# A change to a kernel

A Trainium2 kernel in Tile for eight cores. Each change is traced through the code before it is run; then its result is given, and at the end why.

## The inputs

From the reference program:

~~~python
kernel_name = 'mk_xattn_seq_d2_seqx_r4_f786ad'
~~~

The reference program's inputs, by name, type and shape, before any split over the cores:

~~~text
x: bfloat16 [16, 112, 256]
ctx_768: bfloat16 [16, 375, 192]
L0_xattn_Wq1: bfloat16 [256, 1024]
L0_xattn_Wk1: bfloat16 [256, 1024]
L0_xattn_Wv1: bfloat16 [256, 1024]
L0_xattn_Wo1: bfloat16 [1024, 256]
L0_xattn_bo1: bfloat16 [256]
L0_xattn_Wq2: bfloat16 [256, 1024]
L0_xattn_Wk2: bfloat16 [192, 1024]
L0_xattn_Wv2: bfloat16 [192, 1024]
L0_xattn_Wo2: bfloat16 [1024, 256]
L0_xattn_bo2: bfloat16 [256]
L0_xattn_Wp: bfloat16 [256, 2048]
L0_xattn_bp: bfloat16 [2048]
L0_xattn_Wf: bfloat16 [1024, 256]
L0_xattn_bf: bfloat16 [256]
L0_xattn_g1: bfloat16 [256]
L0_xattn_b1: bfloat16 [256]
L0_xattn_g2: bfloat16 [256]
L0_xattn_b2: bfloat16 [256]
L0_xattn_g3: bfloat16 [256]
L0_xattn_b3: bfloat16 [256]
L1_xattn_Wq: bfloat16 [256, 256]
L1_xattn_bq: bfloat16 [256]
L1_xattn_Wk: bfloat16 [192, 256]
L1_xattn_bk: bfloat16 [256]
L1_xattn_Wv: bfloat16 [192, 256]
L1_xattn_bv: bfloat16 [256]
L1_xattn_Wo: bfloat16 [256, 256]
L1_xattn_bo: bfloat16 [256]
L1_xattn_ln_g: bfloat16 [256]
L1_xattn_ln_b: bfloat16 [256]
L1_xattn_W1: bfloat16 [256, 1024]
L1_xattn_b1: bfloat16 [1024]
L1_xattn_W2: bfloat16 [1024, 256]
L1_xattn_b2: bfloat16 [256]
~~~

## The kernel

This version passes the check below.

~~~python
import contextlib
from concourse import bass, mybir
from concourse.masks import make_identity
BF = mybir.dt.bfloat16
F32 = mybir.dt.float32
I32 = mybir.dt.int32
AF = mybir.ActivationFunctionType
OP = mybir.AluOpType
ACT = mybir.EngineType.Activation
POOL = mybir.EngineType.Pool
DVE = mybir.EngineType.DVE
PE = mybir.EngineType.PE
PSUM = bass.MemoryType.PSUM
NB = 2
T = 112
KT = 125
NH = 16
EPS = 1e-5
LO, HI = 1e-25, 1e25
def input_shard_spec():
    ax = ("core_a", "core_b", "hbm")
    return {"x": (ax, None, None), "ctx_768": (ax, None, None)}
def weave(*lists):
    items = []
    for n, l in enumerate(lists):
        for i, f in enumerate(l):
            items.append(((i + 0.5) / len(l), n, i, f))
    for it in sorted(items, key=lambda t: t[:3]):
        it[3]()
def run(*fs):
    for f in fs:
        if isinstance(f, (list, tuple)):
            run(*f)
        else:
            f()
def kernel(tc, ins, outs):
    nc = tc.nc
    out = outs[0]
    W = lambda l, n: ins["L%d_xattn_%s" % (l, n)]
    with contextlib.ExitStack() as es:
        wp = es.enter_context(tc.sbuf_pool(name="w", bufs=1))
        kp = es.enter_context(tc.sbuf_pool(name="work", bufs=2))
        psS = es.enter_context(tc.tile_pool(name="psS", bufs=2, space=PSUM))
        psV = es.enter_context(tc.tile_pool(name="psV", bufs=2, space=PSUM))
        psM = es.enter_context(tc.tile_pool(name="psM", bufs=2, space=PSUM))
        x_bf = wp.tile([T, NB, 256], BF, name="x_bf")
        nc.sync.dma_start(out=x_bf[:], in_=ins["x"].rearrange("b t f -> t b f"))
        ctx = wp.tile([KT, NB, 3, 192], BF, name="ctx")
        nc.sync.dma_start(out=ctx[:], in_=ins["ctx_768"].rearrange("b (k p) f -> p b k f", p=KT))
        rowsA = wp.tile([8, 128], BF, name="rowsA")
        for i, n in enumerate(("g1", "b1", "g2", "b2")):
            nc.sync.dma_start(out=rowsA[2 * i:2 * i + 2, :], in_=W(0, n).rearrange("(c p) -> c p", p=128))
        def loadw(l, n):
            w = W(l, n)
            kk, m = w.shape
            if kk == 192:
                t = wp.tile([128, 2, m], BF, name="w%d%s" % (l, n))
                for f in range(2):
                    nc.sync.dma_start(out=t[:, f, :], in_=w[64 * f:64 * f + 128, :])
                return t
            t = wp.tile([128, kk // 128, m], BF, name="w%d%s" % (l, n))
            nc.sync.dma_start(out=t[:], in_=w.rearrange("(k p) m -> p k m", p=128))
            return t
        wk2 = loadw(0, "Wk2")
        wq1 = loadw(0, "Wq1")
        wk1 = loadw(0, "Wk1")
        wv1 = loadw(0, "Wv1")
        wv2 = loadw(0, "Wv2")
        wo1 = loadw(0, "Wo1")
        wq2 = loadw(0, "Wq2")
        wo2 = loadw(0, "Wo2")
        lwk = loadw(1, "Wk")
        lwv = loadw(1, "Wv")
        wpp = loadw(0, "Wp")
        wf = loadw(0, "Wf")
        lwq = loadw(1, "Wq")
        lwo = loadw(1, "Wo")
        lw1 = loadw(1, "W1")
        lw2 = loadw(1, "W2")
        mhalf = wp.tile([128, 2], F32, name="mhalf")
        nc.vector.memset(mhalf[:], -0.5)
        warm = wp.tile([128, 2], F32, name="warm")
        nc.scalar.activation(warm[:], mhalf[:], AF.Exp)
        ident = wp.tile([128, 128], BF, name="ident")
        make_identity(nc, ident[:])
        mask = wp.tile([128, 2, T], BF, name="mask")
        iot = wp.tile([128, 1], I32, name="iot")
        nc.gpsimd.iota(iot[:], pattern=[[0, 1]], base=0, channel_multiplier=1)
        def make_mask():
            modd_i = wp.tile([128, 1], I32, name="modd_i")
            nc.vector.tensor_scalar(modd_i[:], iot[:], 4, 1, OP.logical_shift_right, OP.bitwise_and)
            modd = wp.tile([128, 1], F32, name="modd")
            nc.vector.tensor_copy(modd[:], modd_i[:])
            nc.vector.memset(mask[:], 1.0)
            nc.vector.tensor_scalar(mask[:, 1, :], mask[:, 1, :], modd[:], None, OP.mult)
            nc.vector.tensor_tensor(out=mask[:, 0, :], in0=mask[:, 0, :], in1=mask[:, 1, :], op=OP.subtract)
        later = [("bp", 0, 16), ("bq", 1, 2), ("bk", 1, 2), ("b1", 1, 8), ("g3", 0, 2), ("b3", 0, 2),
                 ("ln_g", 1, 2), ("ln_b", 1, 2), ("bv", 1, 2)]
        rows = wp.tile([128, 128], BF, name="rows")
        zer = wp.tile([128, 512], BF, name="zer")
        nc.vector.memset(zer[:].bitcast(F32), 0.0)
        nc.vector.memset(rows[:].bitcast(F32), 0.0)
        col = {("g1", 0): 0, ("b1", 0): 2, ("g2", 0): 4, ("b2", 0): 6}
        r = 0
        for n, l, c in later:
            col[(n, l)] = 8 + r
            r += c
        def load_rows():
            for n, l, c in later:
                r = col[(n, l)] - 8
                nc.gpsimd.dma_start(out=rows[r:r + c, :], in_=W(l, n).rearrange("(c p) -> c p", p=128))
        nrow = r
        vcol = wp.tile([128, 8 + nrow], F32, name="vcol")
        def vc(n, l, i):
            c = col[(n, l)] + i
            return vcol[:, c:c + 1]
        def vcolA():
            pt = psM.tile([128, 8], BF, name="mm")
            nc.tensor.transpose(pt[:], rowsA[:], ident[:8, :8])
            nc.vector.tensor_copy(vcol[:, 0:8], pt[:])
        def vcolB():
            pt = psM.tile([128, 128], BF, name="mm")
            nc.tensor.transpose(pt[:], rows[:], ident[:])
            nc.vector.tensor_copy(vcol[:, 8:8 + nrow], pt[:, 0:nrow])
        def bias_mm(ps, n, l, i, cnt, cols, start):
            c = col[(n, l)] + i - 8
            nc.tensor.matmul(ps, rows[:], ident[:, c:c + cnt].unsqueeze(2).broadcast_to([128, cnt, cols]), start=start, stop=False, skip_group_check=True)
        ctxT = wp.tile([128, 2, NB, 384], BF, name="ctxT")
        nc.vector.memset(ctxT[0:64, 1, :, :].rearrange("p b s -> p (b s)").bitcast(F32), 0.0)
        nc.vector.memset(ctxT[:, 0, :, 375:384], 0.0)
        nc.vector.memset(ctxT[64:128, 1, :, 375:384], 0.0)
        k1 = [wp.tile([128, 8, 128], BF, name="k1_%d" % b) for b in range(NB)]
        PB = [wp.tile([128, 3, NH, 128], BF, name="P%d" % b) for b in range(NB)]
        Vs1 = [wp.tile([T, NH, 65], BF, name="Vs1_%d" % b) for b in range(NB)]
        Vs2 = wp.tile([KT, NB, 3, NH, 65], BF, name="Vs2")
        Vs3 = wp.tile([KT, NB, 3, NH, 17], BF, name="Vs3")
        for b in range(NB):
            nc.vector.memset(k1[b][:, :, T:128], 0.0)
            nc.vector.memset(Vs1[b][:, :, 64:65], 1.0)
        for b in range(NB):
            nc.vector.memset(PB[b][:, 0, :, T:128], 0.0)
        for b in range(NB):
            nc.vector.memset(PB[b][:, 1:3, :, T:128].rearrange("p a b c -> p (a b) c"), 0.0)
        nc.vector.memset(Vs2[:, :, :, :, 64:65].rearrange("p a k b c -> p (a k b) c"), 1.0)
        nc.vector.memset(Vs3[:, :, :, :, 16:17].rearrange("p a k b c -> p (a k b) c"), 1.0)
        bc = {}
        def bcasts():
            for l, n in ((0, "bo1"), (0, "bo2"), (0, "bf"), (1, "bo"), (1, "b2")):
                t = wp.tile([T, 256], BF, name="bc%d%s" % (l, n))
                nc.gpsimd.dma_start(out=t[:], in_=W(l, n)[:].unsqueeze(0).broadcast_to([T, 256]))
                bc[(l, n)] = t
        def evac(o, i, eng):
            if eng == "v":
                nc.vector.tensor_copy(o, i)
            else:
                nc.scalar.copy(o, i)
        def ctx_T(b, f):
            pa = psM.tile([128, 3, 128], BF, name="mm")
            for k in range(3):
                nc.tensor.transpose(pa[:, k, :KT], ctx[:, b, k, f * 64:f * 64 + 128], ident[:KT, :KT])
            lo = 64 * f
            evac(ctxT[lo:, f, b, 0:375].rearrange("p (k t) -> p k t", k=3), pa[lo:, :, :KT], "av"[f])
        K2 = wp.tile([128, 8, NB, 384], BF, name="K2")
        K3 = wp.tile([128, 2, NB, 384], BF, name="K3")
        def k_proj2(m, eng):
            ps = psS.tile([128, 2, 512], F32, name="s")
            for f in range(2):
                for b in range(NB):
                    nc.tensor.matmul(ps[:, b, 0:384], wk2[:, f, m * 128:(m + 1) * 128], ctxT[:, f, b, :], start=(f == 0), stop=(f == 1))
            evac(K2[:, m, :, :], ps[:, :, 0:384], eng)
        def k_half2(b, m):
            ps = psM.tile([128, 384], F32, name="mm")
            for f in range(2):
                nc.tensor.matmul(ps[:], wk2[:, f, m * 128:(m + 1) * 128], ctxT[:, f, b, :], start=(f == 0), stop=(f == 1))
            evac(K2[:, m, b, :], ps[:], "v")
        def k_proj3(b, m):
            ps = psM.tile([128, 384], F32, name="mm")
            bias_mm(ps[:].unsqueeze(1), "bk", 1, m, 1, 384, True)
            for f in range(2):
                nc.tensor.matmul(ps[:], lwk[:, f, m * 128:(m + 1) * 128], ctxT[:, f, b, :], start=False, stop=(f == 1), skip_group_check=True)
            evac(K3[:, m, b, :], ps[:], "av"[b])
        def v_half2(b, k, n):
            ps = psM.tile([128, 512], F32, name="mm")
            for f in range(2):
                nc.tensor.matmul(ps[:], ctxT[:, f, b, k * KT:k * KT + 128], wv2[:, f, n * 512:(n + 1) * 512], start=(f == 0), stop=(f == 1))
            evac(Vs2[:, b, k, n * 8:n * 8 + 8, 0:64], ps[:KT, :].rearrange("p (h d) -> p h d", h=8), "v")
        def v_proj2(b, k, eng):
            ps = psS.tile([128, 2, 512], F32, name="s")
            for f in range(2):
                for n in range(2):
                    nc.tensor.matmul(ps[:, n, :], ctxT[:, f, b, k * KT:k * KT + 128], wv2[:, f, n * 512:(n + 1) * 512], start=(f == 0), stop=(f == 1))
            evac(Vs2[:, b, k, :, 0:64], ps[:KT, :, :].rearrange("p n (h d) -> p (n h) d", h=8), eng)
        def v_proj3(b, k, eng):
            ps = psV.tile([128, 256], F32, name="pv")
            for f in range(2):
                nc.tensor.matmul(ps[:], ctxT[:, f, b, k * KT:k * KT + 128], lwv[:, f, :], start=(f == 0), stop=(f == 1))
            evac(Vs3[:, b, k, :, 0:16], ps[:KT, :].rearrange("p (h d) -> p h d", h=NH), eng)
        rdens = wp.tile([T, 3, NB, NH], F32, name="rdens")
        fin = [wp.tile([T, 256], BF, name="fin%d" % b) for b in range(NB)]
        every = [wp.tile([T, 8, 256], BF, name="every%d" % b) for b in range(NB)]
        ones = wp.tile([T, 128], BF, name="ones")
        nc.vector.memset(ones[:], 1.0)
        cnt_i = wp.tile([1, 1], I32, name="cnt_i")
        NR = 3 * NB * NH
        ok = wp.tile([T, NR], BF, name="ok")
        okn = wp.tile([T, NH + 1], BF, name="okn")
        okb = wp.tile([T, 1], BF, name="okb")
        def in_range(dst, c0, c1):
            rd = rdens[:].rearrange("p l b h -> p (l b h)")[:, c0:c1]
            nc.vector.tensor_scalar(dst, rd, LO, None, OP.is_ge)
            nc.vector.scalar_tensor_tensor(dst, rd, HI, dst, OP.is_le, OP.mult)
        def check_dens0():
            in_range(ok[:, 0:NR - NH], 0, NR - NH)
            with nc.allow_low_precision("counts up to 96 are exact in bf16"):
                nc.vector.tensor_reduce(out=okn[:, NH:NH + 1], in_=ok[:, 0:NR - NH], op=OP.add, axis=mybir.AxisListType.X)
        def check_dens():
            in_range(okn[:, 0:NH], NR - NH, NR)
            with nc.allow_low_precision("counts up to 96 are exact in bf16"):
                nc.vector.tensor_reduce(out=okb[:], in_=okn[:], op=OP.add, axis=mybir.AxisListType.X)
            pc = psV.tile([128, 1], F32, name="pv")
            nc.tensor.matmul(pc[:], ones[:], okb[:], start=True, stop=True)
            nc.vector.tensor_copy(cnt_i[:], pc[0:1, :])
        def chain(b, kp, bt, guard=False):
            S = {}
            st = {}
            def ln_stat(src):
                s6 = kp.tile([T, 6], F32, name="st" + bt)
                mv = kp.tile([T, 2], F32, name="mv" + bt)
                rs = kp.tile([T, 1], F32, name="rs" + bt)
                nc.vector.bn_stats(s6[:], src)
                nc.vector.bn_aggr(mv[:], s6[:])
                nc.vector.tensor_scalar_add(mv[:, 1:2], mv[:, 1:2], EPS)
                nc.gpsimd.tensor_tensor(out=rs[:], in0=mv[:, 1:2], in1=mhalf[:T, 0:1], op=OP.pow)
                st["ln"] = (src, mv, rs)
            def ln_norm():
                src, mv, rs = st["ln"]
                st["xn"] = kp.tile([T, 256], BF, name="xn" + bt)
                nc.vector.tensor_scalar(st["xn"][:], src, mv[:, 0:1], rs[:], OP.subtract, OP.mult)
            def transp(xn, g=None, bb=None):
                pt = psM.tile([128, 2, T], BF, name="mm")
                dst = kp.tile([128, 2, T], BF, name="xT" + bt)
                for k in range(2):
                    nc.tensor.transpose(pt[:, k, :], xn[:, k * 128:(k + 1) * 128], ident[:T, :T])
                if g is None:
                    evac(dst[:], pt[:], "v")
                else:
                    for k in range(2):
                        nc.vector.tensor_scalar(dst[:, k, :], pt[:, k, :], vc(g[0], g[1], k), vc(bb[0], bb[1], k), OP.mult, OP.add)
                return dst
            def o_proj(OT, w, nk, res, dst):
                ps = psM.tile([T, 256], F32, name="mm")
                for k in range(nk):
                    st["mm"] = nc.tensor.matmul(ps[:], OT[:, k, :], w[:, k, :], start=(k == 0), stop=(k == nk - 1))
                nc.vector.tensor_tensor(out=dst, in0=ps[:], in1=res, op=OP.add)
                return ps
            def resb(src, bias, tag):
                t = kp.tile([T, 256], F32, name="rb" + tag + bt, bufs=1)
                nc.gpsimd.tensor_tensor(out=t[:], in0=src, in1=bias[:], op=OP.add)
                return t
            P = PB[b]
            def proj_step(w, dst, m, eng):
                def f():
                    ps = psM.tile([128, 4, T], F32, name="mm")
                    xT = st["xT"]
                    for j in range(4):
                        for k in range(2):
                            nc.tensor.matmul(ps[:, j, :], w[:, k, (m + j) * 128:(m + j + 1) * 128], xT[:, k, :], start=(k == 0), stop=(k == 1))
                    evac(dst()[:, m:m + 4, 0:T], ps[:], eng)
                return f
            def row_max(heads):
                mx = kp.tile([T, NH], F32, name="mx" + bt)
                for grp in heads:
                    ps = psS.tile([128, 2, 512], F32, name="s")
                    for h, j, l, r, pos in grp:
                        kw = {"tile_position": pos} if pos else {}
                        n = r.shape[1]
                        nc.tensor.matmul(ps[:T, j, 0:n], l, r, start=True, stop=True, **kw)
                    for h, j, l, r, pos in grp:
                        nc.vector.tensor_reduce(out=mx[:, h:h + 1], in_=ps[:T, j, 0:r.shape[1]], op=OP.max, axis=mybir.AxisListType.X)
                mneg = kp.tile([T, 128], BF, name="mneg" + bt)
                nc.vector.memset(mneg[:], 0.0)
                nc.vector.tensor_scalar(mneg[:, 0:NH], mx[:], -1.0, None, OP.mult)
                pt = psM.tile([128, T], BF, name="mm")
                nc.tensor.transpose(pt[:], mneg[:], ident[:T, :T])
                mT = kp.tile([128, T], BF, name="mT" + bt)
                nc.vector.tensor_copy(mT[:], pt[:])
                st["mT"] = mT
            def sub_max(o, h, stop):
                nc.tensor.matmul(o, ident[:, h:h + 1].broadcast_to([128, 128]), st["mT"][:], start=False, stop=stop, skip_group_check=True)
            def max64(kslice, nk, kt_n):
                def f():
                    kf = lambda m: K2[:, m, b, 0:KT * 3] if kt_n == 3 else k1[b][:, m, 0:T]
                    row_max([[(2 * m + j, j, st["q"][j * 64:(j + 1) * 64, m, :], kf(m)[j * 64:(j + 1) * 64, :], None) for j in range(2)]
                             for m in range(8)])
                return f
            def exp_steps(kslice, nk, kt_n):
                def step(k, hf):
                    def f():
                        qT = st["q"]
                        ps = psS.tile([128, 2, 512], F32, name="s")
                        for i in range(4):
                            m = hf * 4 + i
                            for j in range(2):
                                st["mm"] = nc.tensor.matmul(ps[:, j, i * T:(i + 1) * T], kslice(m, k)[j * 64:(j + 1) * 64, :],
                                                 qT[j * 64:(j + 1) * 64, m, :], start=(i == 0), stop=(i == 3 and not guard), skip_group_check=True)
                        if guard:
                            for i in range(4):
                                for j in range(2):
                                    sub_max(ps[:, j, i * T:(i + 1) * T], 2 * (hf * 4 + i) + j, i == 3)
                        nc.scalar.activation(P[:nk, k, hf * 8:hf * 8 + 8, 0:T].rearrange("p (j i) q -> p j i q", j=2),
                                             ps[:nk, :, 0:4 * T].rearrange("p j (i q) -> p j i q", i=4), AF.Exp, scale=0.125)
                    return f
                return ([max64(kslice, nk, kt_n)] if guard else []) + [step(k, hf) for hf in range(2) for k in range(kt_n)]
            def pv_steps(li, nk, kt_n, V, engs):
                def mm(g):
                    def f():
                        if g == 0:
                            st["OT"] = kp.tile([128, 8, T], BF, name="OT" + bt, bufs=1)
                        pv = psV.tile([128, 4, 65], F32, name="pv")
                        for i in range(4):
                            m, j = 2 * g + i // 2, i % 2
                            slot = (m // 4) * 8 + j * 4 + m % 4
                            for k in range(kt_n):
                                nc.tensor.matmul(pv[:, i, :], P[:nk, k, slot, :], V(k, 2 * m + j), start=(k == 0), stop=(k == kt_n - 1))
                        rc = rdens[:, li, b, g * 4:g * 4 + 4]
                        nc.vector.reciprocal(rc, pv[:T, :, 64])
                        O = kp.tile([T, 4, 64], BF, name="O" + bt)
                        nc.vector.tensor_tensor(out=O[:], in0=pv[:T, :, 0:64], in1=rc.unsqueeze(2).broadcast_to([T, 4, 64]), op=OP.mult)
                        st["O%d" % g] = O
                    return f
                def tr(g):
                    def f():
                        O = st["O%d" % g]
                        pt = psM.tile([128, 2, T], BF, name="mm")
                        for i in range(2):
                            nc.tensor.transpose(pt[:, i, :], O[:, 2 * i:2 * i + 2, :].rearrange("p a d -> p (a d)"), ident[:T, :T])
                        evac(st["OT"][:, g * 2:g * 2 + 2, :], pt[:], engs[g])
                    return f
                return [mm(0), mm(1), tr(0), mm(2), tr(1), mm(3), tr(2), tr(3)]
            def ln1():
                ln_stat(x_bf[:, b, :])
                ln_norm()
            def xt1():
                st["xT"] = transp(st["xn"], ("g1", 0), ("b1", 0))
                st["q"] = kp.tile([128, 8, T], BF, name="q" + bt)
            def v1(n):
                def f():
                    ps = psM.tile([T, 512], F32, name="mm")
                    for k in range(2):
                        nc.tensor.matmul(ps[:], st["xT"][:, k, :], wv1[:, k, n * 512:(n + 1) * 512], start=(k == 0), stop=(k == 1))
                    evac(Vs1[b][:, n * 8:n * 8 + 8, 0:64], ps[:].rearrange("p (h d) -> p h d", h=8), "av"[n])
                return f
            S["ln1"] = [ln1]
            S["xt1"] = [xt1]
            S["qk1"] = [proj_step(wq1, lambda: st["q"], 0, "a"), proj_step(wq1, lambda: st["q"], 4, "v"),
                        proj_step(wk1, lambda: k1[b], 0, "a"), proj_step(wk1, lambda: k1[b], 4, "v")]
            S["v1"] = [v1(0), v1(1)]
            S["exp1"] = exp_steps(lambda m, k: k1[b][:, m, :], T, 1)
            S["pv1"] = pv_steps(0, T, 1, lambda k, h: Vs1[b][:, h, :], "avav")
            def wo_1():
                st["rb"] = resb(x_bf[:, b, :], bc[(0, "bo1")], "1")
                st["x1"] = kp.tile([T, 256], F32, name="x1" + bt, bufs=1)
                o_proj(st["OT"], wo1, 8, st["rb"][:], st["x1"][:])
                ln_stat(st["x1"][:])
            def ln2():
                st["rb"] = resb(st["x1"][:], bc[(0, "bo2")], "2")
                st["xT"] = transp(st["xn"], ("g2", 0), ("b2", 0))
                st["q"] = kp.tile([128, 8, T], BF, name="q" + bt)
            S["wo1"] = [wo_1, ln_norm, ln2]
            S["q2"] = [proj_step(wq2, lambda: st["q"], 0, "a"), proj_step(wq2, lambda: st["q"], 4, "v")]
            S["exp2"] = exp_steps(lambda m, k: K2[:, m, b, k * KT:k * KT + 128], KT, 3)
            S["pv2"] = pv_steps(1, KT, 3, lambda k, h: Vs2[:, b, k, h, :], "vvvv")
            def wo_2():
                st["x2"] = kp.tile([T, 256], F32, name="x2" + bt, bufs=1)
                o_proj(st["OT"], wo2, 8, st["rb"][:], st["x2"][:])
                ln_stat(st["x2"][:])
            def ln3():
                st["rb"] = resb(st["x2"][:], bc[(0, "bf")], "3")
                st["xT"] = transp(st["xn"], ("g3", 0), ("b3", 0))
                st["hT"] = kp.tile([128, 8, T], BF, name="hT" + bt, bufs=1)
            S["wo2"] = [wo_2, ln_norm, ln3]
            def glu(m):
                def f():
                    ps = psS.tile([128, 2, 512], F32, name="s")
                    xT = st["xT"]
                    for j in (1, 0):
                        o = ps[:, j, 0:4 * T].rearrange("p (i t) -> p i t", i=4)
                        bias_mm(o, "bp", 0, 8 * j + m, 4, T, True)
                        for i in range(4):
                            c = (m + i + 8 * j) * 128
                            for k in range(2):
                                st["mm"] = nc.tensor.matmul(o[:, i, :], wpp[:, k, c:c + 128], xT[:, k, :], start=False, stop=(k == 1 and i == 3), skip_group_check=True)
                    gt = kp.tile([128, 4 * T], BF, name="gt" + bt)
                    nc.scalar.activation(gt[:], ps[:, 1, 0:4 * T], AF.Gelu)
                    nc.vector.tensor_tensor(out=st["hT"][:, m:m + 4, :].rearrange("p i t -> p (i t)"), in0=ps[:, 0, 0:4 * T], in1=gt[:], op=OP.mult)
                return f
            S["glu"] = [glu(0), glu(4)]
            def wff():
                st["x3"] = kp.tile([T, 256], F32, name="x3" + bt, bufs=1)
                st["xn"] = kp.tile([T, 256], BF, name="xn" + bt)
                st["ps3"] = o_proj(st["hT"], wf, 8, st["rb"][:], st["xn"][:])
            def xt3():
                ps = st["ps3"]
                st["xT"] = transp(st["xn"])
            def x3f():
                ps = st["ps3"]
                nc.vector.tensor_tensor(out=st["x3"][:], in0=ps[:], in1=st["rb"][:], op=OP.add)
            def rb4():
                rb = resb(st["x3"][:], bc[(1, "b2")], "4")
                nc.gpsimd.tensor_tensor(out=rb[:], in0=rb[:], in1=bc[(1, "bo")][:], op=OP.add)
                st["rb"] = rb
            def q3():
                qab = kp.tile([128, 2, 2, T], BF, name="qab" + bt, bufs=1)
                ps = psM.tile([128, 2, T], F32, name="mm")
                for m in range(2):
                    for k in range(2):
                        nc.tensor.matmul(ps[:, m, :], lwq[:, k, m * 128:(m + 1) * 128], st["xT"][:, k, :], start=(k == 0), stop=(k == 1))
                for m in range(2):
                    nc.vector.scalar_tensor_tensor(qab[:, m, :, :], ps[:, m, :].unsqueeze(1).broadcast_to([128, 2, T]), vc("bq", 1, m), mask[:], OP.add, OP.mult)
                st["qab"] = qab
            S["wf"] = [wff, xt3, q3, x3f]
            S["rb4"] = [rb4]
            def exp3(k, u):
                def f():
                    ps = psS.tile([128, 2, 512], F32, name="s")
                    for m in range(2):
                        for j in range(2):
                            r = 2 * u + j
                            st["mm"] = nc.tensor.matmul(ps[:, j, m * 224:(m + 1) * 224], K3[32 * r:32 * r + 32, m, b, k * KT:k * KT + 128],
                                             st["qab"][32 * r:32 * r + 32, m, :, :].rearrange("p a t -> p (a t)"),
                                             start=(m == 0), stop=(m == 1 and not guard), skip_group_check=True, tile_position=(32 * r, 0))
                    if guard:
                        for m in range(2):
                            for a in range(2):
                                for j in range(2):
                                    sub_max(ps[:, j, m * 224 + a * T:m * 224 + (a + 1) * T], m * 8 + (2 * u + j) * 2 + a, m == 1 and a == 1)
                    nc.scalar.activation(P[:KT, k, u * 8:u * 8 + 8, 0:T].rearrange("p (j i) q -> p j i q", j=2),
                                         ps[:KT, :, 0:4 * T].rearrange("p j (i q) -> p j i q", i=4), AF.Exp, scale=0.25)
                return f
            def max3():
                row_max([[(m * 8 + r * 2 + a, r % 2, st["qab"][32 * r:32 * r + 32, m, a, :], K3[32 * r:32 * r + 32, m, b, 0:KT * 3], (32 * r, 0))
                          for r in (2 * u, 2 * u + 1)] for m in range(2) for u in range(2) for a in range(2)])
            S["exp3"] = ([max3] if guard else []) + [exp3(k, u) for u in range(2) for k in range(3)]
            def pv3(u):
                def f():
                    if u == 0:
                        st["pv"] = psV.tile([128, NH, 17], F32, name="pv")
                    for h in range(NH):
                        m, rr = divmod(h, 8)
                        r, a = divmod(rr, 2)
                        if r // 2 != u:
                            continue
                        slot = r * 4 + m * 2 + a
                        for k in range(3):
                            nc.tensor.matmul(st["pv"][:, h, :], P[:KT, k, slot, :], Vs3[:, b, k, h, :], start=(k == 0), stop=(k == 2))
                return f
            def nrm3():
                pv = st["pv"]
                rc = rdens[:, 2, b, :]
                nc.vector.reciprocal(rc, pv[:T, :, 16])
                O = kp.tile([T, NH, 16], BF, name="O3" + bt, bufs=1)
                nc.vector.tensor_tensor(out=O[:], in0=pv[:T, :, 0:16], in1=rc.unsqueeze(2).broadcast_to([T, NH, 16]), op=OP.mult)
                pt = psM.tile([128, 2, T], BF, name="mm")
                OT = kp.tile([128, 2, T], BF, name="OT3" + bt, bufs=1)
                for k in range(2):
                    st["mm"] = nc.tensor.transpose(pt[:, k, :], O[:].rearrange("p h d -> p (h d)")[:, k * 128:(k + 1) * 128], ident[:T, :T])
                for k in range(2):
                    nc.vector.tensor_scalar(OT[:, k, :], pt[:, k, :], vc("bv", 1, k), None, OP.add)
                st["OT3"] = OT
            def wo_3():
                o4 = kp.tile([T, 256], F32, name="o4" + bt, bufs=1)
                o_proj(st["OT3"], lwo, 2, bc[(1, "bo")][:], o4[:])
                ln_stat(o4[:])
            def ln4():
                st["xT"] = transp(st["xn"], ("ln_g", 1), ("ln_b", 1))
            S["pv3"] = [pv3(0), pv3(1), nrm3, wo_3, ln_norm, ln4]
            def ffn(h, half):
                def f():
                    if half == 0:
                        st["psf"] = psS.tile([128, 2, 512], F32, name="s")
                    if h == 0 and half == 0:
                        st["g4"] = kp.tile([128, 8, T], BF, name="g4" + bt, bufs=1)
                    ps = st["psf"][:, 0, 0:4 * T].rearrange("p (i t) -> p i t", i=4)
                    if half == 0:
                        bias_mm(ps, "b1", 1, 4 * h, 4, T, True)
                    for i in (2 * half, 2 * half + 1):
                        c = (4 * h + i) * 128
                        for k in range(2):
                            nc.tensor.matmul(ps[:, i, :], lw1[:, k, c:c + 128], st["xT"][:, k, :], start=False, stop=(k == 1 and i == 3), skip_group_check=True)
                    if half == 1:
                        nc.scalar.activation(st["g4"][:, 4 * h:4 * h + 4, :], ps, AF.Gelu)
                return f
            def out_o():
                st["po"] = psV.tile([T, 256], F32, name="pv")
                for k in range(2):
                    nc.tensor.matmul(st["po"][:], st["OT3"][:, k, :], lwo[:, k, :], start=(k == 0), stop=False)
            def out4(h):
                def f():
                    po = st["po"]
                    for k in range(4 * h, 4 * h + 4):
                        nc.tensor.matmul(po[:], st["g4"][:, k, :], lw2[:, k, :], start=False, stop=(k == 7))
                return f
            def out_add():
                nc.vector.tensor_tensor(out=fin[b][:], in0=st["po"][:], in1=st["rb"][:], op=OP.add)
            S["ffn"] = [ffn(0, 0), ffn(0, 1), ffn(1, 0), ffn(1, 1), out_o, out4(0), out4(1), out_add]
            S["st"] = st
            return S
        def after(ch):
            return tc.issue_after(ch["st"]["mm"].ins)
        A, B = chain(0, kp, "0"), chain(1, kp, "1")
        es2 = contextlib.ExitStack()
        es2.enter_context(tc.manual_schedule(engines={ACT, POOL}))
        pw = psS.tile([128, 2, 512], F32, name="s")
        for i in range(8):
            nc.tensor.matmul(pw[:, i % 2, :], zer[:, 0:128], zer[:], start=True, stop=True)
        run(A["ln1"], B["ln1"], vcolA, A["xt1"], B["xt1"], make_mask, load_rows, bcasts)
        run([lambda b=b, f=f: ctx_T(b, f) for b in range(NB) for f in range(2)])
        kk = [lambda m=m: k_proj2(m, "av"[m % 2]) for m in range(8)]
        vv = [lambda b=b, k=k: v_proj2(b, k, "a") for b in range(NB) for k in range(3)]
        k3 = [lambda b=b, m=m: k_proj3(b, m) for b in range(NB) for m in range(2)]
        v3 = [lambda b=b, k=k: v_proj3(b, k, "v") for b in range(NB) for k in range(3)]
        run(kk[0:4])
        weave(A["qk1"] + A["v1"], B["qk1"] + B["v1"], kk[4:6])
        run(A["exp1"])
        weave(B["exp1"], A["pv1"], kk[6:8])
        run(A["wo1"][0], vv[0])
        weave(B["pv1"], vv[1:3])
        run(A["wo1"][1:3], A["q2"], vv[3], B["wo1"][0], vv[4], A["exp2"][0], B["wo1"][1:3], vv[5], vcolB)
        weave(A["exp2"][1:], B["q2"])
        weave(A["pv2"], B["exp2"])
        with tc.manual_schedule(engines={DVE}):
            run(A["wo2"][0], B["pv2"][0:2], A["wo2"][1], B["pv2"][2:4], A["wo2"][2], B["pv2"][4:8], A["glu"][0], B["wo2"][0], A["glu"][1])
            with after(A):
                run(k3[0:2])
            run(B["wo2"][1], A["wf"][0], B["wo2"][2], A["wf"][3], A["wf"][1:3], B["glu"][0], B["glu"][1])
        run(A["exp3"][0])
        with after(A):
            run(v3[0:2])
        run(B["wf"][0], B["wf"][3], A["exp3"][1])
        with after(A):
            run(v3[2], k3[2])
        run(B["wf"][1], A["exp3"][2])
        with after(A):
            run(k3[3])
        run(B["wf"][2], A["rb4"], B["rb4"], A["exp3"][3])
        with after(A):
            run(v3[3:4])
        run(A["exp3"][4])
        with after(A):
            run(v3[4:5])
        run(A["exp3"][5])
        with after(A):
            run(v3[5:6])
        with tc.manual_schedule(engines={PE}):
            run(B["exp3"][0], A["pv3"][0], B["exp3"][1], A["pv3"][1], B["exp3"][2], B["exp3"][3], A["pv3"][2], B["exp3"][4], A["pv3"][3], B["pv3"][0],
                B["exp3"][5], A["pv3"][4], B["pv3"][1], A["pv3"][5], check_dens0, B["pv3"][2], A["ffn"][0], check_dens, B["pv3"][3], A["ffn"][1:6],
                B["pv3"][4:6], A["ffn"][6:8], B["ffn"][0:7])
        es2.close()
        good = nc.values_load(cnt_i[0:1, 0:1], min_val=0, max_val=T * 3 * NB * NH)
        def redo(b):
            with tc.If(good < T * 3 * NB * NH, preferred_fallthrough_block=False):
                with tc.sbuf_pool(name="redo%d" % b, bufs=1) as gp:
                    G = chain(b, gp, "g", True)
                    for n in ("ln1", "xt1", "qk1", "v1", "exp1", "pv1", "wo1", "q2", "exp2", "pv2", "wo2", "glu", "wf", "exp3", "rb4", "pv3", "ffn"):
                        run(G[n])
        redo(0)
        run(B["ffn"][7])
        redo(1)
        with tc.collective(replica_groups=[list(range(8))], shared_outs=[e[:] for e in every], sems=NB) as cc:
            inc = [cc.remote_dma_broadcast_einops(every[b][:], fin[b][:], remote_sem=cc.sems[b], repeat="R p f -> S p R f") for b in range(NB)]
            for b in range(NB):
                cc.wait_inc(cc.sems[b], inc[b], acquire=[every[b][:]])
        for b in range(NB):
            nc.sync.dma_start(out=out.rearrange("(r b) t f -> b t r f", b=NB)[b], in_=every[b][:])
~~~

## The check

Each version is built for the chip and then run in the instruction-level simulator with its race detector on. The run must end, and the outputs must be finite and agree with the reference within bounds. A version can fail by a data race, a semaphore race, a deadlock, NaN or inf, wrong values, a read of memory that it has not written, or a refusal by the build. The simulator fills memory that was never written with NaN and refuses most reads of bytes that still belong to an earlier tile. Tile gives a tile its slot at its first write; tiles of one tag take their slots in the order in which the code first writes them, while other ready work may be reordered; a deadlock over slots is found when the kernel is built.

## Change 1, to the kernel above

~~~diff
--- before.py
+++ after.py
@@ -311,12 +311,16 @@
                                              ps[:nk, :, 0:4 * T].rearrange("p j (i q) -> p j i q", i=4), AF.Exp, scale=0.125)
                     return f
                 return ([max64(kslice, nk, kt_n)] if guard else []) + [step(k, hf) for hf in range(2) for k in range(kt_n)]
+            def pv_tile(n, w):
+                if guard:
+                    return psS.tile([128, 2, 512], F32, name="s")[:, 0, 0:n * w].rearrange("p (n w) -> p n w", n=n)
+                return psV.tile([128, n, w], F32, name="pv")
             def pv_steps(li, nk, kt_n, V, engs):
                 def mm(g):
                     def f():
                         if g == 0:
                             st["OT"] = kp.tile([128, 8, T], BF, name="OT" + bt, bufs=1)
-                        pv = psV.tile([128, 4, 65], F32, name="pv")
+                        pv = pv_tile(4, 65)
                         for i in range(4):
                             m, j = 2 * g + i // 2, i % 2
                             slot = (m // 4) * 8 + j * 4 + m % 4
@@ -444,7 +448,7 @@
             def pv3(u):
                 def f():
                     if u == 0:
-                        st["pv"] = psV.tile([128, NH, 17], F32, name="pv")
+                        st["pv"] = pv_tile(NH, 17)
                     for h in range(NH):
                         m, rr = divmod(h, 8)
                         r, a = divmod(rr, 2)
@@ -491,17 +495,17 @@
                         nc.scalar.activation(st["g4"][:, 4 * h:4 * h + 4, :], ps, AF.Gelu)
                 return f
             def out_o():
-                st["po"] = psV.tile([T, 256], F32, name="pv")
+                st["po"] = pv_tile(1, 256)[:T, 0, :]
                 for k in range(2):
-                    nc.tensor.matmul(st["po"][:], st["OT3"][:, k, :], lwo[:, k, :], start=(k == 0), stop=False)
+                    nc.tensor.matmul(st["po"], st["OT3"][:, k, :], lwo[:, k, :], start=(k == 0), stop=False)
             def out4(h):
                 def f():
                     po = st["po"]
                     for k in range(4 * h, 4 * h + 4):
-                        nc.tensor.matmul(po[:], st["g4"][:, k, :], lw2[:, k, :], start=False, stop=(k == 7))
+                        nc.tensor.matmul(po, st["g4"][:, k, :], lw2[:, k, :], start=False, stop=(k == 7))
                 return f
             def out_add():
-                nc.vector.tensor_tensor(out=fin[b][:], in0=st["po"][:], in1=st["rb"][:], op=OP.add)
+                nc.vector.tensor_tensor(out=fin[b][:], in0=st["po"], in1=st["rb"][:], op=OP.add)
             S["ffn"] = [ffn(0, 0), ffn(0, 1), ffn(1, 0), ffn(1, 1), out_o, out4(0), out4(1), out_add]
             S["st"] = st
             return S
@@ -563,6 +567,8 @@
                     G = chain(b, gp, "g", True)
                     for n in ("ln1", "xt1", "qk1", "v1", "exp1", "pv1", "wo1", "q2", "exp2", "pv2", "wo2", "glu", "wf", "exp3", "rb4", "pv3", "ffn"):
                         run(G[n])
+                    if b == 0:
+                        nc.vector.tensor_copy(B["st"]["rb"][0:1, 0:1], B["st"]["rb"][0:1, 0:1])
         redo(0)
         run(B["ffn"][7])
         redo(1)
~~~

### Trace

**Step 1. The hunks.**
- Hunk 1 adds `pv_tile(n, w)`. With `guard` it gives a view into a `psS` tile (tag "s", two slots of two banks). Without it, it gives a `psV` tile `[128, n, w]` (tag "pv").
- Hunk 1 also makes `mm(g)` use `pv = pv_tile(4, 65)`.
- Hunk 2 sets `st["pv"] = pv_tile(NH, 17)`.
- Hunk 3 sets `st["po"] = pv_tile(1, 256)[:T, 0, :]`, and the three uses drop `[:]`.
- Hunk 4 adds, inside the `tc.If` of `redo(0)` only, a Vector copy of `B["st"]["rb"][0:1, 0:1]` onto itself.

**Step 2. Shapes in the unguarded chains A and B.** `pv_tile(4, 65)` returns `psV.tile([128, 4, 65], F32, name="pv")`, the same shape and tag as the removed line. `pv_tile(NH, 17)` returns `[128, 16, 17]`, again the same. For `po` the tile was `[T, 256]` and is now `[128, 1, 256]`, cut to `[112, 256]`. That is 1024 bytes per partition, and a PSUM tile is padded to a bank in any case. The matmul writes 112 rows, since `st["OT3"][:, k, :]` has T columns, and `out_add` reads exactly those 112 rows. Rows 112 to 127 are never read. The main path therefore keeps its slots, banks and order on tag "pv".

**Step 3. Shapes in the guarded chain.** `psS.tile([128, 2, 512], F32, name="s")[:, 0, 0:n * w]` has widths 4·65 = 260, 16·17 = 272 and 1·256 = 256. All are below 512 fp32, so each view stays in the first bank of its slot; the Trainium skill's PSUM page limits one matmul output to one 2 KiB bank. The rearrange `"p (n w) -> p n w"` splits a contiguous run, giving strides w and 1. Uses such as `pv[:, i, :]`, `pv[:T, :, 64]` and `st["pv"][:, h, :]` index three dims, which the view has. For `po` the indexing `[:T, 0, :]` leaves `[112, 256]`, matching `st["rb"][:]` and `fin[b][:]`.

**Step 4. Accumulation inside the shared bank.** Could one group's start clear another's bits? In `mm(g)`, i = 0 runs k = 0 to `kt_n - 1` to its stop before i = 1 starts. In `pv3`, each h finishes k = 0..2 before the next h. A later start clears bits but not data, and finished columns receive no further accumulation. For `po` there is one start, `start=(k == 0)` in `out_o`. Then k = 1 and the eight matmuls of `out4` accumulate in columns 0 to 255. Nothing between them writes that slot, because no "s" tile is requested after `out_o` in `S["ffn"]`.

**Step 5. Slots of tag "s" in `redo(0)`.** With two slots and more users, can the order lock?
- exp1: `row_max` takes eight tiles in turn, each released by its `tensor_reduce`; then two exp tiles, each released by its activation.
- pv1: `mm(0)` to `mm(3)` take four tiles. Each is freed by the reciprocal and multiply traced in that same `mm`. `tr(g)` uses `psM` and reads the SBUF tile `O`, so it does not hold a psS slot.
- exp2 and pv2 repeat this with three key tiles.
- glu(0) and glu(4) take one each, freed by the Gelu and the multiply.
- exp3: six tiles, each freed by its activation. Then `pv3(0)` takes one, held over `pv3(1)` until `nrm3` has read it. Between these no other "s" is taken; `wo_3` and `ln4` use `psM`.
- ffn: `ffn(0,0)` takes slot x, freed by the Gelu in `ffn(0,1)`. `ffn(1,0)` takes slot y, freed by the Gelu in `ffn(1,1)`. `out_o` takes x again, freed by `out_add`.

No tile's release lies behind the first write of a later "s" tile, so there is no cycle.

**Step 6. Tiles alive across the If.** Chain B runs `B["ffn"][0:7]` before the If, so its `po` holds one "pv" slot until `B["ffn"][7]`. The guarded chain no longer asks for "pv" at all, so this live tile cannot block it. Are any "s" tiles alive when `redo(0)` begins? B's last `psf` is read by the Gelu in `ffn(1, 1)`, which is part of `[0:7]`, and A's are read earlier. Both slots become free by work placed before the If. `redo(1)` likewise uses only psS and psM.

**Step 7. The new copy: whose `rb` is it?** `B["st"]` is chain B's dict; `G` has its own. The last assignment in B before `redo(0)` is in `rb4`: `st["rb"] = rb`, a `kp` tile named "rb4" + "1", `bufs=1`. `B["rb4"]` is run ahead of `A["exp3"][3]`. Its bytes are written by two GpSimd `tensor_tensor` instructions over all `[T, 256]`. No other tile carries that tag, and its last reader, `out_add` of B, comes after `redo(0)` in the code. So the tile is written and still alive at the copy.

**Step 8. Is the copy legal and harmless?** It is a Vector fp32 SBUF-to-SBUF copy of one element, source and destination identical. The Trainium skill's VectorE page warns of partial overlaps in two-port modes; here one element reads and writes one address, so no second half exists to be overtaken. The value is unchanged, so `out_add` of B adds the same numbers.

**Step 9. Ordering that the copy adds.** `out_add` of B now reads bytes that the If may write, so it stays behind the If. The If in turn needs `rb` (GpSimd work before it) and `good` from `cnt_i`, written by `check_dens`. Does anything inside the If wait on `out_add` of B? That would need B's `po` slot or `fin[1]`. G for b = 0 writes `fin[0]` and takes no "pv" slot, by step 5. So the dependency runs one way. When the branch is not taken, the value stands and Tile's own semaphores cover the join; no hand-written wait appears here.

**Step 10. Engines around the new uses.** GpSimd touches none of the moved PSUM views; the readers are `nc.vector.reciprocal` and `nc.vector.tensor_tensor`. The latter has one PSUM tensor input and one SBUF input, so the limit of one PSUM input holds. `tc.issue_after` uses `st["mm"]`, which no hunk alters. Semaphores of the collective are not touched, and `fin[1]` is still written by `out_add`, then possibly by `redo(1)`, before the broadcast.

**Step 11. Weighing.** Each suspicion closed. The riskiest new access is the copy on B's `rb` inside the If; it closes with `st["rb"] = rb` in `rb4`, a single-slot tile last read by `out_add` after the If. The next is the psS view for `po`, closed by 256 columns in one bank with no later "s" request in the guarded chain. The forecast is a pass, with leftover doubt about how the If joins the new dependency.

Verdict before the run: it passes the check (chance of passing: 88 in 100).

### Result

The version passed the check.

## Why change 1 passed

A near version deadlocked:

~~~text
concourse.bass_interp.DeadlockException: Deadlock detected!
Tile pv_1731 (needed by I-1578, BassTileConditionalBlock from kernel.py::561) is waiting for a slot of tag 'pv' (without tag= or offset=, a tile's tag is its name) of pool 'psV' (bufs=2); only 1 of that tag's slots is held (by pv_1551), but this control-flow block can't start until as many are free as its body uses.
If the tiles on a line above must be live at the same time, raise bufs= for their tag or give some of them another tag.
Core 0, ins I-2416, InstTensorTensor from kernel.py::504 deadlocked waiting for instruction I-2414, InstTensorCopy from kernel.py::567 to complete in instruction I-2416
[cut]
~~~

From that version to this one:

~~~diff
--- before.py
+++ after.py
@@ -312,4 +312,8 @@
                     return f
                 return ([max64(kslice, nk, kt_n)] if guard else []) + [step(k, hf) for hf in range(2) for k in range(kt_n)]
+            def pv_tile(n, w):
+                if guard:
+                    return psS.tile([128, 2, 512], F32, name="s")[:, 0, 0:n * w].rearrange("p (n w) -> p n w", n=n)
+                return psV.tile([128, n, w], F32, name="pv")
             def pv_steps(li, nk, kt_n, V, engs):
                 def mm(g):
@@ -317,5 +321,5 @@
                         if g == 0:
                             st["OT"] = kp.tile([128, 8, T], BF, name="OT" + bt, bufs=1)
-                        pv = psV.tile([128, 4, 65], F32, name="pv")
+                        pv = pv_tile(4, 65)
                         for i in range(4):
                             m, j = 2 * g + i // 2, i % 2
@@ -445,5 +449,5 @@
                 def f():
                     if u == 0:
-                        st["pv"] = psV.tile([128, NH, 17], F32, name="pv")
+                        st["pv"] = pv_tile(NH, 17)
                     for h in range(NH):
                         m, rr = divmod(h, 8)
@@ -492,15 +496,15 @@
                 return f
             def out_o():
-                st["po"] = psV.tile([T, 256], F32, name="pv")
+                st["po"] = pv_tile(1, 256)[:T, 0, :]
                 for k in range(2):
-                    nc.tensor.matmul(st["po"][:], st["OT3"][:, k, :], lwo[:, k, :], start=(k == 0), stop=False)
+                    nc.tensor.matmul(st["po"], st["OT3"][:, k, :], lwo[:, k, :], start=(k == 0), stop=False)
             def out4(h):
                 def f():
                     po = st["po"]
                     for k in range(4 * h, 4 * h + 4):
-                        nc.tensor.matmul(po[:], st["g4"][:, k, :], lw2[:, k, :], start=False, stop=(k == 7))
+                        nc.tensor.matmul(po, st["g4"][:, k, :], lw2[:, k, :], start=False, stop=(k == 7))
                 return f
             def out_add():
-                nc.vector.tensor_tensor(out=fin[b][:], in0=st["po"][:], in1=st["rb"][:], op=OP.add)
+                nc.vector.tensor_tensor(out=fin[b][:], in0=st["po"], in1=st["rb"][:], op=OP.add)
             S["ffn"] = [ffn(0, 0), ffn(0, 1), ffn(1, 0), ffn(1, 1), out_o, out4(0), out4(1), out_add]
             S["st"] = st
~~~

The easiest place to break was the entry of `redo(0)`'s `tc.If`. `B["ffn"][0:7]` runs before it, so chain B's `po` still holds one of the two "pv" slots. That slot is freed by `run(B["ffn"][7])`, the `out_add` after the block. `out_add` reads `st["rb"]`, which the added copy inside the block rewrites, so it must wait for the block.

In the near version the guarded chain also drew on `psV`. The message states the deciding rule: the block "can't start until as many are free as its body uses", while one slot "is held (by pv_1551)". That tile is B's `po`, the only "pv" tile written before the block whose last reader stands after it. The message also names I-2416, the InstTensorTensor of line 504, waiting for I-2414, the InstTensorCopy of line 567. Counted from the hunk headers, line 504 of the near version is the add in `out_add` and line 567 is the added copy. So the block waits for the slot, the slot for `out_add`, and `out_add` for the block.

Here `if guard: return psS.tile([128, 2, 512], F32, name="s")...` serves `mm(g)`, `pv3` and `out_o`, so the body asks for no "pv" slot and the cycle is cut. The "s" slots are free at entry, since their last readers, the Gelus of `ffn`, stand before the block. Each view has 260, 272 or 256 fp32, which fits one 512-value bank (PSUM page).

In the kernel before change 1 both chains shared `psV`, but nothing in the block was needed by B's `out_add`.

The trace in hindsight. The forecast was right. Step 6 decided it: "The guarded chain no longer asks for "pv" at all", together with step 9, which found that `out_add` of B now stays behind the If. The rule that a block needs its slots free before it starts was not stated, but step 6's check that both "s" slots are free at entry meets it for that tag.

Step 5 is false in "exp3: six tiles": with `guard`, `S["exp3"]` begins with `max3`, whose `row_max` has 2·2·2 = 8 groups, so fourteen "s" tiles. Those eight are freed by their reductions, so the conclusion stands.

The result settles step 11's doubt about the If's new dependency for the build and, in the simulator, for the path these inputs took; the chip is not run.

To carry over. When an instruction inside a conditional block becomes a dependency of work after it, check whether that later work frees a tile slot of a tag the block's body uses. The block can't start until as many of that tag's slots are free as its body uses for tiles that do not hold one yet.
